# Reordering the last chunk's schedule on the tensor, scalar and vector engines, with the final fc2 moved to an accumulator bank

A Trainium2 kernel in raw Bass, reviewed for correctness before it was run.

## The reference

~~~python
import numpy as np
import jax
import jax.numpy as jnp
def _softmax(x, axis=-1):
    return jax.nn.softmax(x, axis=axis)
def _gelu(x):
    return jax.nn.gelu(x, approximate=True)
def _silu(x):
    return jax.nn.silu(x)
def _sigmoid(x):
    return jax.nn.sigmoid(x)
def _layernorm(x, axis=-1, eps=1e-05):
    m = jnp.mean(x, axis=axis, keepdims=True)
    v = jnp.var(x, axis=axis, keepdims=True)
    return (x - m) / jnp.sqrt(v + eps)
def _scatter_add(tgt, idx, src, axis=0):
    return tgt.at[idx].add(src)
def _segment_sum(src, seg, n):
    return jax.ops.segment_sum(src, seg, n)
kernel_name = 'mk_dlrm_tower_d1_rec_r8_86a3d9'
def setup_inputs(seed: int=0):
    np.random.seed(seed)
    _w = jnp.asarray
    def _rec_inputs():
        import jax
        import jax.numpy as jnp
        _tk = jax.random.key(seed)
        dense_ctx = jax.random.normal(jax.random.fold_in(_tk, 190), (2048, 16), jnp.float32)
        ids = jnp.stack([jax.random.randint(jax.random.fold_in(_tk, 200 + f), (2048,), 0, v, jnp.int32) for f, v in enumerate([1000, 125000, 1000, 1250, 12500, 1250, 12500, 1250, 1250, 1250, 12500, 1000, 1000, 1000, 1250, 12500, 1250, 1000, 12500, 1000, 1000, 12500, 1250, 1250, 1000, 1000, 1000])], axis=1)
        tbl_0 = 0.05 * jax.random.normal(jax.random.fold_in(_tk, 500 + 0), (1000, 128), jnp.float32)
        tbl_1 = 0.05 * jax.random.normal(jax.random.fold_in(_tk, 500 + 1), (125000, 128), jnp.float32)
        tbl_2 = 0.05 * jax.random.normal(jax.random.fold_in(_tk, 500 + 2), (1000, 128), jnp.float32)
        tbl_3 = 0.05 * jax.random.normal(jax.random.fold_in(_tk, 500 + 3), (1250, 128), jnp.float32)
        tbl_4 = 0.05 * jax.random.normal(jax.random.fold_in(_tk, 500 + 4), (12500, 128), jnp.float32)
        tbl_5 = 0.05 * jax.random.normal(jax.random.fold_in(_tk, 500 + 5), (1250, 128), jnp.float32)
        tbl_6 = 0.05 * jax.random.normal(jax.random.fold_in(_tk, 500 + 6), (12500, 128), jnp.float32)
        tbl_7 = 0.05 * jax.random.normal(jax.random.fold_in(_tk, 500 + 7), (1250, 128), jnp.float32)
        tbl_8 = 0.05 * jax.random.normal(jax.random.fold_in(_tk, 500 + 8), (1250, 128), jnp.float32)
        tbl_9 = 0.05 * jax.random.normal(jax.random.fold_in(_tk, 500 + 9), (1250, 128), jnp.float32)
        tbl_10 = 0.05 * jax.random.normal(jax.random.fold_in(_tk, 500 + 10), (12500, 128), jnp.float32)
        tbl_11 = 0.05 * jax.random.normal(jax.random.fold_in(_tk, 500 + 11), (1000, 128), jnp.float32)
        tbl_12 = 0.05 * jax.random.normal(jax.random.fold_in(_tk, 500 + 12), (1000, 128), jnp.float32)
        tbl_13 = 0.05 * jax.random.normal(jax.random.fold_in(_tk, 500 + 13), (1000, 128), jnp.float32)
        tbl_14 = 0.05 * jax.random.normal(jax.random.fold_in(_tk, 500 + 14), (1250, 128), jnp.float32)
        tbl_15 = 0.05 * jax.random.normal(jax.random.fold_in(_tk, 500 + 15), (12500, 128), jnp.float32)
        tbl_16 = 0.05 * jax.random.normal(jax.random.fold_in(_tk, 500 + 16), (1250, 128), jnp.float32)
        tbl_17 = 0.05 * jax.random.normal(jax.random.fold_in(_tk, 500 + 17), (1000, 128), jnp.float32)
        tbl_18 = 0.05 * jax.random.normal(jax.random.fold_in(_tk, 500 + 18), (12500, 128), jnp.float32)
        tbl_19 = 0.05 * jax.random.normal(jax.random.fold_in(_tk, 500 + 19), (1000, 128), jnp.float32)
        tbl_20 = 0.05 * jax.random.normal(jax.random.fold_in(_tk, 500 + 20), (1000, 128), jnp.float32)
        tbl_21 = 0.05 * jax.random.normal(jax.random.fold_in(_tk, 500 + 21), (12500, 128), jnp.float32)
        tbl_22 = 0.05 * jax.random.normal(jax.random.fold_in(_tk, 500 + 22), (1250, 128), jnp.float32)
        tbl_23 = 0.05 * jax.random.normal(jax.random.fold_in(_tk, 500 + 23), (1250, 128), jnp.float32)
        tbl_24 = 0.05 * jax.random.normal(jax.random.fold_in(_tk, 500 + 24), (1000, 128), jnp.float32)
        tbl_25 = 0.05 * jax.random.normal(jax.random.fold_in(_tk, 500 + 25), (1000, 128), jnp.float32)
        tbl_26 = 0.05 * jax.random.normal(jax.random.fold_in(_tk, 500 + 26), (1000, 128), jnp.float32)
        _rk = jax.random.fold_in(_tk, 7)
        W_top1 = 0.0161733 * jax.random.normal(jax.random.fold_in(_tk, 801), (3823, 512), jnp.float32)
        W_top2 = 0.0441942 * jax.random.normal(jax.random.fold_in(_tk, 802), (512, 256), jnp.float32)
        W_top3 = 0.0625 * jax.random.normal(jax.random.fold_in(_tk, 803), (256, 1), jnp.float32)
        b_top1 = jnp.zeros((512,), jnp.float32)
        b_top2 = jnp.zeros((256,), jnp.float32)
        return (dense_ctx, ids, tbl_0, tbl_1, tbl_2, tbl_3, tbl_4, tbl_5, tbl_6, tbl_7, tbl_8, tbl_9, tbl_10, tbl_11, tbl_12, tbl_13, tbl_14, tbl_15, tbl_16, tbl_17, tbl_18, tbl_19, tbl_20, tbl_21, tbl_22, tbl_23, tbl_24, tbl_25, tbl_26, W_top1, b_top1, W_top2, b_top2, W_top3)
    dense_ctx, ids, tbl_0, tbl_1, tbl_2, tbl_3, tbl_4, tbl_5, tbl_6, tbl_7, tbl_8, tbl_9, tbl_10, tbl_11, tbl_12, tbl_13, tbl_14, tbl_15, tbl_16, tbl_17, tbl_18, tbl_19, tbl_20, tbl_21, tbl_22, tbl_23, tbl_24, tbl_25, tbl_26, W_top1, b_top1, W_top2, b_top2, W_top3 = _rec_inputs()
    def _L0_rec_setup():
        import jax, jax.numpy as jnp
        import numpy as np
        NUM_FEATURES = 27
        FEATURE_DIM = 128
        BATCH = 2048
        _TRIU_I, _TRIU_J = np.triu_indices(NUM_FEATURES, k=1)
        key = jax.random.key(seed)
        embeddings = jax.random.normal(key, (BATCH, NUM_FEATURES, FEATURE_DIM), dtype=jnp.float32)
        return {'embeddings': embeddings}
    _L0_rec_all = _L0_rec_setup()
    _L0_rec_in = {k: v for k, v in _L0_rec_all.items() if k in ()}
    del _L0_rec_all
    return {'dense_ctx': dense_ctx, 'ids': ids, 'tbl_0': tbl_0, 'tbl_1': tbl_1, 'tbl_2': tbl_2, 'tbl_3': tbl_3, 'tbl_4': tbl_4, 'tbl_5': tbl_5, 'tbl_6': tbl_6, 'tbl_7': tbl_7, 'tbl_8': tbl_8, 'tbl_9': tbl_9, 'tbl_10': tbl_10, 'tbl_11': tbl_11, 'tbl_12': tbl_12, 'tbl_13': tbl_13, 'tbl_14': tbl_14, 'tbl_15': tbl_15, 'tbl_16': tbl_16, 'tbl_17': tbl_17, 'tbl_18': tbl_18, 'tbl_19': tbl_19, 'tbl_20': tbl_20, 'tbl_21': tbl_21, 'tbl_22': tbl_22, 'tbl_23': tbl_23, 'tbl_24': tbl_24, 'tbl_25': tbl_25, 'tbl_26': tbl_26, 'W_top1': W_top1, 'b_top1': b_top1, 'W_top2': W_top2, 'b_top2': b_top2, 'W_top3': W_top3}
def reference(dense_ctx, ids, tbl_0, tbl_1, tbl_2, tbl_3, tbl_4, tbl_5, tbl_6, tbl_7, tbl_8, tbl_9, tbl_10, tbl_11, tbl_12, tbl_13, tbl_14, tbl_15, tbl_16, tbl_17, tbl_18, tbl_19, tbl_20, tbl_21, tbl_22, tbl_23, tbl_24, tbl_25, tbl_26, W_top1, b_top1, W_top2, b_top2, W_top3):
    import jax
    import jax.numpy as jnp
    def _L0_rec_ref(embeddings):
        import jax, jax.numpy as jnp
        import numpy as np
        NUM_FEATURES = 27
        FEATURE_DIM = 128
        BATCH = 2048
        _TRIU_I, _TRIU_J = np.triu_indices(NUM_FEATURES, k=1)
        B = embeddings.shape[0]
        interactions = jnp.einsum('bfd,bgd->bfg', embeddings, embeddings)
        flat_interactions = interactions[:, _TRIU_I, _TRIU_J]
        flat_embeddings = embeddings.reshape(B, -1)
        return jnp.concatenate([flat_embeddings, flat_interactions], axis=1)
    e = jnp.stack([tbl_0[ids[:, 0]], tbl_1[ids[:, 1]], tbl_2[ids[:, 2]], tbl_3[ids[:, 3]], tbl_4[ids[:, 4]], tbl_5[ids[:, 5]], tbl_6[ids[:, 6]], tbl_7[ids[:, 7]], tbl_8[ids[:, 8]], tbl_9[ids[:, 9]], tbl_10[ids[:, 10]], tbl_11[ids[:, 11]], tbl_12[ids[:, 12]], tbl_13[ids[:, 13]], tbl_14[ids[:, 14]], tbl_15[ids[:, 15]], tbl_16[ids[:, 16]], tbl_17[ids[:, 17]], tbl_18[ids[:, 18]], tbl_19[ids[:, 19]], tbl_20[ids[:, 20]], tbl_21[ids[:, 21]], tbl_22[ids[:, 22]], tbl_23[ids[:, 23]], tbl_24[ids[:, 24]], tbl_25[ids[:, 25]], tbl_26[ids[:, 26]]], axis=1)
    z = _L0_rec_ref(e)
    z = z.reshape(z.shape[0], -1)
    h = jnp.concatenate([z, dense_ctx], axis=1)
    h = jnp.maximum(h @ W_top1 + b_top1, 0.0)
    h = jnp.maximum(h @ W_top2 + b_top2, 0.0)
    y = h @ W_top3
    return y
_drawn_inputs = setup_inputs
def setup_inputs(seed=0):
    import zlib
    import numpy as np
    out = dict(_drawn_inputs(seed))
    spreads = {'b_top1': (0.0, 0.1), 'b_top2': (0.0, 0.1)}
    factors = {}
    for name, (base, spread) in spreads.items():
        noise = np.random.default_rng([zlib.crc32(name.encode()), seed]).standard_normal(out[name].shape)
        drawn = base * np.exp(spread * noise) if base else spread * noise
        out[name] = jnp.asarray(drawn.astype(out[name].dtype))
    for name, factor in factors.items():
        out[name] = (out[name] * factor).astype(out[name].dtype)
    return out
~~~

## The kernel before

This version passed the check below.

~~~python
from contextlib import ExitStack
import numpy as np
import concourse.bass as bass
from concourse import mybir
F32 = mybir.dt.float32
F32R = mybir.dt.float32r
ALU = mybir.AluOpType
ACT = mybir.ActivationFunctionType
P = 128
NF = 27
BATCH, DENSE, H1, H2 = 2048, 16, 512, 256
NC = BATCH // P
NPAIR = NF * (NF - 1) // 2
SHIFTS = NPAIR // NF
TAIL = NPAIR + DENSE + 1
KT = -(-TAIL // P)
KLAST = TAIL - (KT - 1) * P
NK = NF + KT
NT = NK + H2 * (H1 // P) // H1
GROUP = 4
NG = -(-NF // GROUP)
FP = 32
Q = P // FP
QUADS = P // (Q * Q)
SLOTS = 18
AHEAD = 6
STAGE = 4
def features(g):
    return range(g * GROUP, min((g + 1) * GROUP, NF))
def mlp_tower(nc, t, out):
    ids = t["ids"].rearrange("(c p) f -> c p f", p=P)
    dense = t["dense_ctx"].rearrange("(c t j) d -> c j t d", t=FP, j=Q)
    with ExitStack() as ctx:
        def sb(name, shape, dt=F32):
            return ctx.enter_context(nc.sbuf_tensor(name, shape, dt))
        def psum(name, shape):
            return ctx.enter_context(nc.psum_tensor(name, shape, F32))
        def sem(name):
            return ctx.enter_context(nc.semaphore(name))
        w1h = sb("w1_high", [P, NK, H1], F32R)
        w1l = sb("w1_low", [P, NK, H1], F32R)
        xs = [sb(f"x_split{i}", [P, 2, P, FP], F32R) for i in range(2)]
        rows = sb("rows", [P, SLOTS, P])
        AW = (NF + SHIFTS) * NF
        arena = sb("arena", [P, max(AW + NF * FP, STAGE * H1)])
        w_stage = arena[:, 0:STAGE * H1].rearrange("p (s n) -> p s n", s=STAGE)
        d_feat = arena[:, 0:NF * FP].rearrange("p (g t) -> p g t", t=FP)
        full = arena[:, 0:AW].rearrange("p (g f) -> p g f", f=NF)
        d_samp = arena[:, AW:AW + NF * FP].rearrange("p (g f) -> p g f", f=FP)
        h1 = arena[:, AW:AW + H1]
        h2 = arena[:, AW:AW + H2]
        packed = sb("packed", [P, KT * P])
        th = sb("turned_high", [P, H1 // P, P], F32R)
        tl = sb("turned_low", [P, H1 // P, P], F32R)
        w2h = sb("w2_high", [P, H1 // P, H2], F32R)
        w2l = sb("w2_low", [P, H1 // P, H2], F32R)
        b2 = sb("b2", [P, H2])
        w3 = sb("w3", [P, H2])
        ident = sb("ident", [P, P])
        idx = [sb(f"idx{i}", [P, NF], t["ids"].dtype) for i in range(2)]
        y = sb("y", [P, NC])
        yt = arena[0:NC, AW:AW + P]
        acc = [psum(f"acc{i}", [P, H1]) for i in range(2)]
        xt = psum("x_turned_bank", [P, GROUP, P])
        gram = [psum(f"gram{i}", [P, Q, 2, P]) for i in range(2)]
        misc = psum("misc", [P, H1])
        misc_turn = misc[:, :].rearrange("p (k b) -> p k b", b=P)
        gathered = [sem(f"gathered{s}") for s in range(SLOTS)]
        idx_in = [sem(f"idx_in{i}") for i in range(2)]
        w_in = [sem(f"w_in{s}") for s in range(STAGE)]
        w_high, w_low = sem("w_high"), sem("w_low")
        ident_in, consts_in, cleared = sem("ident_in"), sem("consts_in"), sem("cleared")
        dense_in, slots_freed = sem("dense_in"), sem("slots_freed")
        x_turned, x_high, x_low = sem("x_turned"), sem("x_high"), sem("x_low")
        gram_done, gram_read = sem("gram_done"), sem("gram_read")
        gram_half = sem("gram_half")
        d_turned, full_done, pack_done = sem("d_turned"), sem("full_done"), sem("pack_done")
        pair_turned, pair_high, pair_low = sem("pair_turned"), sem("pair_high"), sem("pair_low")
        acc_done, h1_done = sem("acc_done"), sem("h1_done")
        h1_turned, h1t_high, h1t_low = sem("h1_turned"), sem("h1t_high"), sem("h1t_low")
        fc2_done, h2_done, y_done = sem("fc2_done"), sem("h2_done"), sem("y_done")
        y_turned, y_copied, stored = sem("y_turned"), sem("y_copied"), sem("stored")
        CONSTS = 2 * 16
        def tile_rows(k):
            return KLAST if k == NK - 1 else P
        def weights_before(g):
            return range((g - 1) * GROUP + AHEAD if g else 0, min(g * GROUP + AHEAD, NT))
        def split_tile(k):
            n = tile_rows(k)
            if k < NK:
                return w1h[0:n, k, :], w1l[0:n, k, :]
            ks = slice((k - NK) * (H1 // H2), (k - NK + 1) * (H1 // H2))
            return [w[:, ks, :].rearrange("p k n -> p (k n)") for w in (w2h, w2l)]
        def slot_of(par, f):
            n = par * NF + f
            return n % SLOTS, n // SLOTS
        USES = 2 * NF // SLOTS
        block = ctx.enter_context(nc.Block())
        @block.sync
        def _(sp):
            def load_ids(m, par, c):
                sp.dma_start(idx[par][:, :], ids[c]).then_inc(idx_in[par], 16)
            def load_dense(c):
                for j in range(Q):
                    sp.dma_start(packed[FP * j:FP * j + FP, NPAIR:NPAIR + DENSE],
                                 dense[c, j]).then_inc(dense_in, 16)
            load_ids(0, 0, 0)
            sp.dma_start(ident[:, :], t["ident"]).then_inc(ident_in, 16)
            load_ids(0, 1, 1)
            w2_tiles = t["W_top2"].rearrange("(t k p) n -> t p k n", p=P, k=H1 // H2)
            for k in range(NT):
                n, stage, a = tile_rows(k), w_stage[:, k % STAGE], (k - NF) * P
                if k >= STAGE:
                    sp.wait_ge(w_low, k - STAGE + 1)
                if k < NF:
                    sp.dma_start(stage, t["w1"][k * P:(k + 1) * P]).then_inc(w_in[k % STAGE], 16)
                elif k < NK:
                    sp.dma_start(stage[0:n], t["w1_tail"][a:a + n]).then_inc(w_in[k % STAGE], 16)
                else:
                    sp.dma_start(stage.rearrange("p (k n) -> p k n", n=H2), w2_tiles[k - NK]).then_inc(w_in[k % STAGE], 16)
            sp.dma_start(b2[:, :], t["b_top2"].to_broadcast([P, H2])).then_inc(consts_in, 16)
            sp.dma_start(w3[:, :], t["W_top3"].to_broadcast([P, H2])).then_inc(consts_in, 16)
            sp.wait_ge(cleared, 1)
            load_dense(0)
            def chunk(m, par, last=False):
                c = 2 * m + par
                if not last:
                    sp.wait_ge(x_turned, (c + 1) * NF)
                    load_ids(m, par, c + 2)
                if not (last and par == 1):
                    sp.wait_ge(pair_turned, c + 1)
                    load_dense(c + 1)
            with sp.Fori(0, NC // 2 - 1) as m:
                for par in range(2):
                    chunk(m, par)
            for par in range(2):
                chunk(NC // 2 - 1, par, last=True)
            sp.wait_ge(y_copied, 1)
            sp.dma_start(out.rearrange("(c p) o -> c (p o)", p=P), yt).then_inc(stored, 16)
            sp.wait_ge(stored, 16)
        @block.gpsimd
        def _(pool):
            def gathers(m, par, first=False):
                pool.wait_ge(idx_in[par], 16 * (m + 1))
                for f in range(NF):
                    slot, _ = slot_of(par, f)
                    n = par * NF + f - SLOTS
                    if n >= 0 or not first:
                        pool.wait_ge(x_turned, m * (2 * NF) + n + 1)
                    if not first:
                        pool.sem_inc(slots_freed, 1)
                    nc.gpsimd.indirect_dma_start(
                        rows[:, slot, :], None, t[f"tbl_{f}"],
                        bass.IndirectOffsetOnAxis(ap=idx[par][:, f:f + 1], axis=0),
                    ).then_inc(gathered[slot], 16)
            for par in range(2):
                gathers(0, par, first=True)
            with pool.Fori(1, NC // 2) as m:
                for par in range(2):
                    gathers(m, par)
        @block.tensor
        def _(pe):
            def turn(m, par, f):
                slot, use = slot_of(par, f)
                pe.wait_ge(gathered[slot], (m * USES + use + 1) * 16)
                if f % GROUP == 0 and not (isinstance(m, int) and m == 0 and par == 0 and f == 0):
                    pe.wait_ge(x_low, (m * 2 + par) * NG + f // GROUP)
                nc.tensor.transpose(xt[:, f % GROUP, :], rows[:, slot, :], ident[:, :]).then_inc(x_turned, 1)
            def turn_group(m, par, g):
                for f in features(g):
                    turn(m, par, f)
            def fc1(m, par, fs, first=False):
                for f in fs:
                    if f == 0 and not first:
                        pe.wait_ge(h1_done, m * 2 + par - 1)
                    if f % GROUP == 0:
                        pe.wait_ge(x_low, (m * 2 + par) * NG + f // GROUP + 1)
                    if first and par == 0:
                        pe.wait_ge(w_low, f + 1)
                    xh, xl = xs[par][:, 0, :, f], xs[par][:, 1, :, f]
                    nc.tensor.matmul(acc[par][:, :], xh, w1h[:, f, :], start=f == 0, stop=False)
                    nc.tensor.matmul(acc[par][:, :], xh, w1l[:, f, :], start=False, stop=False)
                    nc.tensor.matmul(acc[par][:, :], xl, w1h[:, f, :], start=False, stop=False)
            def grams(m, par, q):
                if isinstance(m, int) and m == 0 and par == 0 and q < 2:
                    pe.wait_ge(cleared, 1)
                else:
                    pe.wait_ge(gram_read, (m * 2 + par) * QUADS + q - 1)
                for i in range(Q):
                    s = (q * Q + i) * Q
                    mm = nc.tensor.matmul(gram[q % 2][:, i, :, :], xs[par][:, 0, s:s + Q, :],
                                          xs[par][:, :, s:s + Q, :], start=True, stop=True)
                mm.then_inc(gram_done, 1)
            def turn_pairs(m, par, c):
                pe.wait_ge(pack_done, c + 1)
                pe.wait_ge(dense_in, (c + 1) * (Q * 16))
                if not (isinstance(c, int) and c == 0):
                    pe.wait_ge(h2_done, c)
                for k in range(KT):
                    tr = nc.tensor.transpose(misc_turn[:, k, :], packed[:, k * P:(k + 1) * P], ident[:, :])
                tr.then_inc(pair_turned, 1)
            def fc1_pairs(m, par, c):
                pe.wait_ge(pair_high, c + 1)
                if isinstance(c, int) and c == 0:
                    pe.wait_ge(w_low, NK)
                size = [P] * (KT - 1) + [KLAST]
                for k, n in enumerate(size):
                    nc.tensor.matmul(acc[par][:, :], th[0:n, k, :], w1h[0:n, NF + k, :], start=False, stop=False)
                    nc.tensor.matmul(acc[par][:, :], th[0:n, k, :], w1l[0:n, NF + k, :], start=False, stop=False)
                pe.wait_ge(pair_low, c + 1)
                for k, n in enumerate(size):
                    mm = nc.tensor.matmul(acc[par][:, :], tl[0:n, k, :], w1h[0:n, NF + k, :],
                                          start=False, stop=k == KT - 1)
                mm.then_inc(acc_done, 1)
            def turn_h1(c):
                pe.wait_ge(h1_done, c + 1)
                for k in range(H1 // P):
                    tr = nc.tensor.transpose(misc_turn[:, k, :], h1[:, k * P:(k + 1) * P], ident[:, :])
                tr.then_inc(h1_turned, 1)
            def fc2(c):
                pe.wait_ge(h1t_low, c + 1)
                if isinstance(c, int) and c == 0:
                    pe.wait_ge(w_low, NT)
                for k in range(H1 // P):
                    nc.tensor.matmul(misc[:, 0:H2], th[:, k, :], w2h[:, k, :], start=k == 0, stop=False)
                    nc.tensor.matmul(misc[:, 0:H2], th[:, k, :], w2l[:, k, :], start=False, stop=False)
                for k in range(H1 // P):
                    mm = nc.tensor.matmul(misc[:, 0:H2], tl[:, k, :], w2h[:, k, :], start=False, stop=k == H1 // P - 1)
                mm.then_inc(fc2_done, 1)
            def before(m, par):
                return (m, 0) if par else (m - 1, 1)
            def chunk(m, par, first=False, last=False):
                c = 2 * m + par
                pm, pp = before(m, par)
                for g in range(NG):
                    fs = features(g)
                    turn_group(*((m, par, g + 1) if g + 1 < NG else (m, 1, 0) if par == 0 else (m + 1, 0, 0)))
                    if g == 0 and not first:
                        turn_h1(c - 2)
                    if g < QUADS // 2:
                        grams(pm, pp, 2 * g)
                    fc1(m, par, fs[:1] if g == 6 else fs[:2], first)
                    if g == 6:
                        fc1_pairs(pm, pp, c - 1)
                    if g < QUADS // 2:
                        grams(pm, pp, 2 * g + 1)
                    if g == 1 and not first:
                        fc2(c - 2)
                    fc1(m, par, fs[1:] if g == 6 else fs[2:], first)
                    if g == 5:
                        turn_pairs(pm, pp, c - 1)
            def first_chunk():
                turn_group(0, 0, 0)
                for g in range(NG):
                    fs, ahead = list(features(g)), list(features(g + 1)) if g + 1 < NG else []
                    for f in ahead[:2]:
                        turn(0, 0, f)
                    fc1(0, 0, fs[:1], first=True)
                    for f in ahead[2:]:
                        turn(0, 0, f)
                    fc1(0, 0, fs[1:], first=True)
                turn_group(0, 1, 0)
            def last_chunk():
                m, c = NC // 2 - 1, NC - 1
                turn_group(m, 1, 1)
                turn_h1(c - 2)
                for q in range(QUADS):
                    grams(m, 0, q)
                    fc1(m, 1, [q])
                    if q in (1, 3, 5):
                        turn_group(m, 1, (q + 3) // 2)
                    if q == 4:
                        fc2(c - 2)
                fc1(m, 1, [8])
                turn_group(m, 1, 5)
                fc1(m, 1, [9, 10])
                turn_group(m, 1, 6)
                fc1(m, 1, [11, 12, 13])
                turn_pairs(m, 0, c - 1)
                fc1(m, 1, [14, 15])
                fc1_pairs(m, 0, c - 1)
                grams(m, 1, 0)
                fc1(m, 1, [16])
                grams(m, 1, 1)
                turn_h1(c - 1)
                grams(m, 1, 2)
                fc1(m, 1, [17])
                grams(m, 1, 3)
                fc1(m, 1, [18])
                grams(m, 1, 4)
                fc2(c - 1)
                grams(m, 1, 5)
                fc1(m, 1, [19])
                grams(m, 1, 6)
                fc1(m, 1, [20])
                grams(m, 1, 7)
                fc1(m, 1, range(21, NF))
                turn_pairs(m, 1, c)
                fc1_pairs(m, 1, c)
                turn_h1(c)
                fc2(c)
            pe.wait_ge(ident_in, 16)
            first_chunk()
            chunk(0, 1, first=True)
            with pe.Fori(1, NC // 2 - 1) as m:
                for par in range(2):
                    chunk(m, par)
            chunk(NC // 2 - 1, 0)
            last_chunk()
            pe.wait_ge(y_done, NC)
            nc.tensor.transpose(misc[0:NC, 0:P], y[:, :], ident[:, :]).then_inc(y_turned, 1)
        @block.scalar
        def _(act):
            def high(m, par, g):
                n = len(features(g))
                a = g * GROUP
                act.wait_ge(x_turned, (m * 2 + par) * NF + a + n)
                nc.scalar.copy(xs[par][:, 0, :, a:a + n].rearrange("p s f -> p f s"), xt[:, 0:n, :]).then_inc(x_high, 1)
            def w_split(k):
                act.wait_ge(w_in[k % STAGE], 16 * (k // STAGE + 1))
                nc.scalar.copy(split_tile(k)[0], w_stage[0:tile_rows(k), k % STAGE, :]).then_inc(w_high, 1)
            def half_high(c, q):
                act.wait_ge(gram_done, c * QUADS + q + 1)
                if q == 0:
                    if isinstance(c, int) and c == 0:
                        act.wait_ge(w_low, NT)
                    else:
                        act.wait_ge(pack_done, c)
                for j in range(Q):
                    a = FP * j
                    d = d_feat[a:a + FP, :, q * Q:(q + 1) * Q].rearrange("p g t -> p t g")
                    ins = nc.scalar.mul(d, gram[q % 2][a:a + FP, :, 0, a:a + NF], 0.5)
                ins.then_inc(gram_half, 1)
            def pack(c):
                act.wait_ge(full_done, 2 * (c + 1))
                if not (isinstance(c, int) and c == 0):
                    act.wait_ge(pair_turned, c)
                diagonals = bass.AP(full.tensor, full.offset + NF, [list(full.ap[0]), [NF, SHIFTS], [NF + 1, NF]])
                nc.scalar.copy(packed[:, 0:NPAIR].rearrange("p (k f) -> p k f", f=NF), diagonals).then_inc(pack_done, 1)
            def pairs_high(c):
                act.wait_ge(pair_turned, c + 1)
                nc.scalar.copy(th[:, 0:KT, :].rearrange("p k (t j) -> p k j t", j=Q),
                               misc_turn[:, 0:KT, :].rearrange("p k (j t) -> p k j t", j=Q)).then_inc(pair_high, 1)
            def relu1(par, c):
                act.wait_ge(acc_done, c + 1)
                nc.scalar.activation(h1, acc[par][:, :], ACT.Relu).then_inc(h1_done, 1)
            def h1_copy(c):
                act.wait_ge(h1_turned, c + 1)
                nc.scalar.copy(th[:, :, :], misc_turn).then_inc(h1t_high, 1)
            def chunk(m, par, first=False):
                c = 2 * m + par
                for g in range(NG):
                    high(*((m, par, g + 1) if g + 1 < NG else (m, 1, 0) if par == 0 else (m + 1, 0, 0)))
                    if g == 0 and not first:
                        h1_copy(c - 2)
                    if g < QUADS // 2:
                        half_high(c - 1, 2 * g)
                        half_high(c - 1, 2 * g + 1)
                    if g == 4:
                        pack(c - 1)
                    if g == 5:
                        pairs_high(c - 1)
                    if g == 6:
                        relu1(1 - par, c - 1)
            def first_chunk():
                for g in range(NG + 1):
                    for k in weights_before(g):
                        w_split(k)
                    high(*((0, 0, g) if g < NG else (0, 1, 0)))
            def last_chunk():
                m, c = NC // 2 - 1, NC - 1
                high(m, 1, 1)
                h1_copy(c - 2)
                for q in range(QUADS):
                    half_high(c - 1, q)
                    if q in (1, 3, 5):
                        high(m, 1, (q + 3) // 2)
                high(m, 1, 5)
                pack(c - 1)
                high(m, 1, 6)
                pairs_high(c - 1)
                relu1(0, c - 1)
                half_high(c, 0)
                half_high(c, 1)
                h1_copy(c - 1)
                for q in range(2, QUADS):
                    half_high(c, q)
                pack(c)
                pairs_high(c)
                relu1(1, c)
                h1_copy(c)
            first_chunk()
            chunk(0, 1, first=True)
            with act.Fori(1, NC // 2 - 1) as m:
                for par in range(2):
                    chunk(m, par)
            chunk(NC // 2 - 1, 0)
            last_chunk()
        @block.vector
        def _(dve):
            def low(m, par, g):
                n = len(features(g))
                a = g * GROUP
                dve.wait_ge(x_high, (m * 2 + par) * NG + g + 1)
                nc.vector.tensor_tensor(xs[par][:, 1, :, a:a + n].rearrange("p s f -> p f s"), xt[:, 0:n, :],
                                        xs[par][:, 0, :, a:a + n].rearrange("p s f -> p f s").bitcast(F32),
                                        ALU.subtract).then_inc(x_low, 1)
            def w_split(k):
                n = tile_rows(k)
                dve.wait_ge(w_high, k + 1)
                whole, (high, low_part) = w_stage[0:n, k % STAGE, :], split_tile(k)
                nc.vector.tensor_tensor(low_part, whole, high.bitcast(F32), ALU.subtract).then_inc(w_low, 1)
            def add_low(c, q):
                dve.wait_ge(gram_half, c * QUADS + q + 1)
                for j in range(Q):
                    a = FP * j
                    d = d_feat[a:a + FP, :, q * Q:(q + 1) * Q].rearrange("p g t -> p t g")
                    ins = nc.vector.tensor_tensor(d, gram[q % 2][a:a + FP, :, 1, a:a + NF], d, ALU.add)
                ins.then_inc(gram_read, 1)
            def fill_full(c):
                dve.wait_ge(gram_read, (c + 1) * QUADS)
                if not (isinstance(c, int) and c == 0):
                    dve.wait_ge(h2_done, c)
                    dve.wait_ge(y_done, c)
                nc.vector.transpose(d_samp.rearrange("p g f -> p (g f)"), d_feat.rearrange("p g t -> p (g t)")).then_inc(d_turned, 1)
                dve.wait_ge(d_turned, c + 1)
                for a, n in ((0, NF), (NF, SHIFTS)):
                    nc.vector.tensor_tensor(full[:, a:a + n, :], d_samp[:, 0:n, 0:NF],
                                            d_samp[:, 0:NF, 0:n].rearrange("p f g -> p g f"),
                                            ALU.add).then_inc(full_done, 1)
            def pairs_low(c):
                dve.wait_ge(pair_high, c + 1)
                nc.vector.tensor_tensor(tl[:, 0:KT, :].rearrange("p k (t j) -> p k j t", j=Q),
                                        misc_turn[:, 0:KT, :].rearrange("p k (j t) -> p k j t", j=Q),
                                        th[:, 0:KT, :].rearrange("p k (t j) -> p k j t", j=Q).bitcast(F32),
                                        ALU.subtract).then_inc(pair_low, 1)
            def h1_low(c):
                dve.wait_ge(h1t_high, c + 1)
                nc.vector.tensor_tensor(tl[:, :, :], misc_turn, th[:, :, :].bitcast(F32), ALU.subtract).then_inc(h1t_low, 1)
            def result(c):
                dve.wait_ge(fc2_done, c + 1)
                if isinstance(c, int) and c == 0:
                    dve.wait_ge(consts_in, CONSTS)
                nc.vector.tensor_tensor(h2, misc[:, 0:H2], b2[:, :], ALU.add).then_inc(h2_done, 1)
                dve.wait_ge(h2_done, c + 1)
                col = y[:, c:c + 1] if isinstance(c, int) else y[:, bass.ds(c, 1)]
                nc.vector.scalar_tensor_tensor(h2, h2, 0.0, w3[:, :], ALU.max, ALU.mult, accum_out=col).then_inc(y_done, 1)
            def chunk(m, par, first=False):
                c = 2 * m + par
                for g in range(NG):
                    low(*((m, par, g + 1) if g + 1 < NG else (m, 1, 0) if par == 0 else (m + 1, 0, 0)))
                    if g == 0 and not first:
                        h1_low(c - 2)
                    if g < QUADS // 2:
                        add_low(c - 1, 2 * g)
                        add_low(c - 1, 2 * g + 1)
                    if g == 1 and not first:
                        result(c - 2)
                    if g == 4:
                        fill_full(c - 1)
                    if g == 5:
                        pairs_low(c - 1)
            def first_chunk():
                for g in range(NG + 1):
                    for k in weights_before(g):
                        w_split(k)
                    low(*((0, 0, g) if g < NG else (0, 1, 0)))
            def last_chunk():
                m, c = NC // 2 - 1, NC - 1
                low(m, 1, 1)
                h1_low(c - 2)
                for q in range(QUADS):
                    add_low(c - 1, q)
                    if q in (1, 3, 5):
                        low(m, 1, (q + 3) // 2)
                    if q == 4:
                        result(c - 2)
                low(m, 1, 5)
                fill_full(c - 1)
                low(m, 1, 6)
                pairs_low(c - 1)
                for q in range(QUADS):
                    add_low(c, q)
                    if q == 1:
                        h1_low(c - 1)
                    if q == 4:
                        result(c - 1)
                fill_full(c)
                pairs_low(c)
                h1_low(c)
                result(c)
            for x in xs:
                for part in range(2):
                    nc.vector.memset(x[:, part, :, NF:FP].bitcast(F32), 0.0)
            nc.vector.memset(packed[:, NPAIR + DENSE:TAIL], 1.0)
            nc.vector.memset(packed[:, TAIL:], 0.0).then_inc(cleared, 1)
            first_chunk()
            chunk(0, 1, first=True)
            with dve.Fori(1, NC // 2 - 1) as m:
                for par in range(2):
                    chunk(m, par)
            chunk(NC // 2 - 1, 0)
            last_chunk()
            dve.wait_ge(y_turned, 1)
            nc.vector.tensor_copy(yt, misc[0:NC, 0:P]).then_inc(y_copied, 1)
def kernel(**inputs):
    import numpy as _np
    import concourse.bacc as _bacc
    from concourse import mybir as _mybir
    from concourse.bass_utils import run_bass_kernel_spmd as _run
    nc = _bacc.Bacc("TRN2", target_bir_lowering=False, num_devices=1, dynamic_dma_scratch_size=6144)
    given = {k: _np.ascontiguousarray(v) for k, v in inputs.items()}
    w1 = given.pop("W_top1")
    b1 = given.pop("b_top1")
    at = {}
    for i, j in zip(*_np.triu_indices(NF, k=1)):
        at[int(i), int(j)] = len(at)
    order = [at[min(f, (f + k) % NF), max(f, (f + k) % NF)] for k in range(1, SHIFTS + 1) for f in range(NF)]
    pair_rows = w1[NF * P:NF * P + NPAIR][_np.array(order)]
    given["w1"] = w1[:NF * P]
    given["w1_tail"] = _np.concatenate([pair_rows, w1[NF * P + NPAIR:], b1[None, :]], axis=0)
    given["b_top2"] = given["b_top2"].reshape(1, H2)
    given["W_top3"] = given["W_top3"].reshape(1, H2)
    given["ident"] = _np.eye(P, dtype=_np.float32)
    arrays, tensors = {}, {}
    for name, a in given.items():
        a = _np.ascontiguousarray(a)
        arrays[f"in_{name}_dram"] = a
        tensors[name] = nc.dram_tensor(f"in_{name}_dram", a.shape, _mybir.dt.from_np(a.dtype), kind="ExternalInput").ap()
    out = nc.dram_tensor("out_0_dram", (BATCH, 1), F32, kind="ExternalOutput").ap()
    mlp_tower(nc, tensors, out)
    r = _run(nc, [arrays], core_ids=[0])
    return r.results[0]["out_0_dram"]
~~~

## The change

The last batch chunk has no successor to hide its tail behind, so the change reorders its work on PE, ACT and DVE. Chunk 14's pair, h1 and fc2 stages now finish before chunk 15's Gram products begin, and some of the remaining fc1 matmuls are spread between those products. The very last fc2 accumulates into the idle `acc[0]` bank instead of `misc`. It can therefore start its high-part matmuls as soon as `h1t_high` arrives, while DVE still reads `misc` for the low part.

~~~diff
--- before.py
+++ after.py
@@ -216,17 +216,21 @@
                 pe.wait_ge(h1_done, c + 1)
                 for k in range(H1 // P):
                     tr = nc.tensor.transpose(misc_turn[:, k, :], h1[:, k * P:(k + 1) * P], ident[:, :])
                 tr.then_inc(h1_turned, 1)
-            def fc2(c):
-                pe.wait_ge(h1t_low, c + 1)
+            def fc2(c, bank=misc):
+                pe.wait_ge(h1t_high, c + 1)
+                if bank is misc:
+                    pe.wait_ge(h1t_low, c + 1)
                 if isinstance(c, int) and c == 0:
                     pe.wait_ge(w_low, NT)
                 for k in range(H1 // P):
-                    nc.tensor.matmul(misc[:, 0:H2], th[:, k, :], w2h[:, k, :], start=k == 0, stop=False)
-                    nc.tensor.matmul(misc[:, 0:H2], th[:, k, :], w2l[:, k, :], start=False, stop=False)
+                    nc.tensor.matmul(bank[:, 0:H2], th[:, k, :], w2h[:, k, :], start=k == 0, stop=False)
+                    nc.tensor.matmul(bank[:, 0:H2], th[:, k, :], w2l[:, k, :], start=False, stop=False)
+                if bank is not misc:
+                    pe.wait_ge(h1t_low, c + 1)
                 for k in range(H1 // P):
-                    mm = nc.tensor.matmul(misc[:, 0:H2], tl[:, k, :], w2h[:, k, :], start=False, stop=k == H1 // P - 1)
+                    mm = nc.tensor.matmul(bank[:, 0:H2], tl[:, k, :], w2h[:, k, :], start=False, stop=k == H1 // P - 1)
                 mm.then_inc(fc2_done, 1)
             def before(m, par):
                 return (m, 0) if par else (m - 1, 1)
             def chunk(m, par, first=False, last=False):
@@ -266,40 +270,36 @@
                 turn_h1(c - 2)
                 for q in range(QUADS):
                     grams(m, 0, q)
                     fc1(m, 1, [q])
-                    if q in (1, 3, 5):
-                        turn_group(m, 1, (q + 3) // 2)
+                    if q == 1:
+                        turn_group(m, 1, 2)
+                    if q == 3:
+                        fc2(c - 2)
                     if q == 4:
-                        fc2(c - 2)
-                fc1(m, 1, [8])
+                        turn_group(m, 1, 3)
+                fc1(m, 1, [8, 9])
+                turn_group(m, 1, 4)
+                fc1(m, 1, [10, 11])
+                turn_pairs(m, 0, c - 1)
+                fc1(m, 1, [12])
+                fc1_pairs(m, 0, c - 1)
+                fc1(m, 1, [13])
+                turn_h1(c - 1)
                 turn_group(m, 1, 5)
-                fc1(m, 1, [9, 10])
+                fc1(m, 1, [14, 15])
+                fc2(c - 1)
                 turn_group(m, 1, 6)
-                fc1(m, 1, [11, 12, 13])
-                turn_pairs(m, 0, c - 1)
-                fc1(m, 1, [14, 15])
-                fc1_pairs(m, 0, c - 1)
-                grams(m, 1, 0)
-                fc1(m, 1, [16])
-                grams(m, 1, 1)
-                turn_h1(c - 1)
-                grams(m, 1, 2)
-                fc1(m, 1, [17])
-                grams(m, 1, 3)
-                fc1(m, 1, [18])
-                grams(m, 1, 4)
-                fc2(c - 1)
-                grams(m, 1, 5)
-                fc1(m, 1, [19])
-                grams(m, 1, 6)
-                fc1(m, 1, [20])
-                grams(m, 1, 7)
-                fc1(m, 1, range(21, NF))
+                fc1(m, 1, [16, 17])
+                for q in range(QUADS):
+                    grams(m, 1, q)
+                    if q % 2:
+                        fc1(m, 1, [18 + q // 2])
+                fc1(m, 1, range(18 + QUADS // 2, NF))
                 turn_pairs(m, 1, c)
                 fc1_pairs(m, 1, c)
                 turn_h1(c)
-                fc2(c)
+                fc2(c, acc[0])
             pe.wait_ge(ident_in, 16)
             first_chunk()
             chunk(0, 1, first=True)
             with pe.Fori(1, NC // 2 - 1) as m:
@@ -372,19 +372,18 @@
                 high(m, 1, 1)
                 h1_copy(c - 2)
                 for q in range(QUADS):
                     half_high(c - 1, q)
-                    if q in (1, 3, 5):
-                        high(m, 1, (q + 3) // 2)
-                high(m, 1, 5)
+                    if q in (1, 4):
+                        high(m, 1, 2 + q // 4)
                 pack(c - 1)
-                high(m, 1, 6)
+                high(m, 1, 4)
                 pairs_high(c - 1)
                 relu1(0, c - 1)
-                half_high(c, 0)
-                half_high(c, 1)
                 h1_copy(c - 1)
-                for q in range(2, QUADS):
+                high(m, 1, 5)
+                high(m, 1, 6)
+                for q in range(QUADS):
                     half_high(c, q)
                 pack(c)
                 pairs_high(c)
                 relu1(1, c)
@@ -436,13 +435,13 @@
                                         ALU.subtract).then_inc(pair_low, 1)
             def h1_low(c):
                 dve.wait_ge(h1t_high, c + 1)
                 nc.vector.tensor_tensor(tl[:, :, :], misc_turn, th[:, :, :].bitcast(F32), ALU.subtract).then_inc(h1t_low, 1)
-            def result(c):
+            def result(c, bank=misc):
                 dve.wait_ge(fc2_done, c + 1)
                 if isinstance(c, int) and c == 0:
                     dve.wait_ge(consts_in, CONSTS)
-                nc.vector.tensor_tensor(h2, misc[:, 0:H2], b2[:, :], ALU.add).then_inc(h2_done, 1)
+                nc.vector.tensor_tensor(h2, bank[:, 0:H2], b2[:, :], ALU.add).then_inc(h2_done, 1)
                 dve.wait_ge(h2_done, c + 1)
                 col = y[:, c:c + 1] if isinstance(c, int) else y[:, bass.ds(c, 1)]
                 nc.vector.scalar_tensor_tensor(h2, h2, 0.0, w3[:, :], ALU.max, ALU.mult, accum_out=col).then_inc(y_done, 1)
             def chunk(m, par, first=False):
@@ -470,26 +469,25 @@
                 low(m, 1, 1)
                 h1_low(c - 2)
                 for q in range(QUADS):
                     add_low(c - 1, q)
-                    if q in (1, 3, 5):
-                        low(m, 1, (q + 3) // 2)
-                    if q == 4:
+                    if q == 3:
                         result(c - 2)
+                    if q in (1, 4):
+                        low(m, 1, 2 + q // 4)
+                fill_full(c - 1)
+                low(m, 1, 4)
+                pairs_low(c - 1)
+                h1_low(c - 1)
                 low(m, 1, 5)
-                fill_full(c - 1)
+                result(c - 1)
                 low(m, 1, 6)
-                pairs_low(c - 1)
                 for q in range(QUADS):
                     add_low(c, q)
-                    if q == 1:
-                        h1_low(c - 1)
-                    if q == 4:
-                        result(c - 1)
                 fill_full(c)
                 pairs_low(c)
                 h1_low(c)
-                result(c)
+                result(c, acc[0])
             for x in xs:
                 for part in range(2):
                     nc.vector.memset(x[:, part, :, NF:FP].bitcast(F32), 0.0)
             nc.vector.memset(packed[:, NPAIR + DENSE:TAIL], 1.0)
~~~

## The check

The check is the build for the chip, then a run in the instruction-level simulator with its race detector on. The run must end, and the outputs must be finite and agree with the reference within bounds. The ways it can end:

A. it passes
B. a data race: two accesses to the same memory (SBUF, PSUM or DRAM) that nothing orders, a PSUM bank conflict among them
C. a semaphore race: a wait that different increments can meet, or an increment or clear that is not ordered with a wait and can change what the wait sees
D. deadlock or hang: instructions wait on each other for ever, whether the build finds the cycle, the simulator stops, or the run times out
E. NaN or inf turns up in an output or on the way
F. wrong values: finite, but they differ from the reference by more than the check allows
G. a read of memory that was never written or still holds another tile's data, or an access out of bounds
H. the build refuses the kernel: no space, an operand or instruction that the hardware rules do not allow, or a check of the builder such as low-precision accumulation
I. the chip stops the program with an error

## The review, before the run

All changes fall in `last_chunk` (m=7, c=15) and in `fc2` and `result` (the `bank` argument, and an `h1t_high` wait in `fc2`). Apart from that wait in `fc2`, the loops and the SP and Pool programs are unchanged.

**xs[1], read by the chunk-15 Grams (least trusted).** `grams(m, 1, q)` reads `xs[par][:, :, s:s + Q, :]`, which covers all 32 feature columns, high and low. Columns 24..26 are written by ACT `high(7,1,6)` and DVE `low(7,1,6)`, which brings `x_low` to 15*7+7 = 112. `grams` itself waits only on `gram_read`, so the split must be ordered by some earlier PE wait.

- Steady state: `fc1` at f=24 waits `x_low` for group 6 before the next chunk's Grams.
- Old last chunk: `fc1_pairs(m, 0, c - 1)` stood directly before `grams(m, 1, 0)`. DVE ran `low(m, 1, 6)` before `pairs_low(c - 1)`, so `pair_low >= 15` implied that group 6 was split.
- New last chunk: DVE runs `pairs_low(14)`, `h1_low(14)`, `low(5)`, `result(14)`, `low(6)`. The `pair_low` wait no longer covers group 6.

The nearest PE waits on `h1t_low`, `x_low` and `gram_read` up to `grams(7,1,1)` are these:

- `fc2(14)` waits `h1t_low >= 15`, which is before low(5).
- `turn(24)` waits `x_low >= 105+6 = 111`, which covers group 5 only.
- `fc1` at f=16 waits `x_low >= 110`; f=17 waits for nothing.
- `grams(7,1,0)` waits `gram_read >= 119`, from add_low(14,6). `grams(7,1,1)` waits 120, from add_low(14,7). Both additions precede low(6) on DVE.

Nothing on PE waits for `x_low >= 112` or `x_high >= 112` between turning features 24..26 and these two Grams. Only `grams(7,1,2)`, with `gram_read >= 121` from add_low(15,0), follows low(6). The explicit group-6 wait comes later still, at `fc1` f=24.

So q=0 and q=1 read `xs[1]` samples 0..31 while ACT and DVE may still be writing columns 24..26. If PE got there first it would read chunk 13's finite leftovers. The six fc1 matmuls for features 16 and 17 give some delay but no ordering. DVE must also finish `result(14)` before low(6).

**misc.**
- turn_h1(13), fc2(13) and result(13) run in order, and turn_pairs(14) waits `h2_done >= 14`.
- turn_h1(14) waits `h1_done >= 15`, which follows acc_done and pair_low, so both pair readers are finished.
- turn_pairs(15) waits `h2_done >= 15`. Safe.

**acc[0] for the final fc2.** Its last reader is relu1(0,14). turn_h1(14) already waited `h1_done >= 15`. DVE's `h1_low(15)` reads `misc`, a different bank. `result(c, acc[0])` waits `fc2_done >= 16`. Safe.

**th and tl.**
- h1_copy(14) follows turn_h1(14), which follows fc1_pairs(14).
- pairs_high(15) follows turn_pairs(15), which PE issues after fc2(14).
- fc2's split waits cover th through `h1t_high` and tl through `h1t_low`. Safe.

**arena aliases (h1, h2, d_samp; d_feat, full).**
- fill_full(14) waits `h2_done` and `y_done >= 14`.
- relu1(14) follows pair_low, so d_samp has been consumed.
- result(14) writes h2 only after fc2(14), so turn_h1(14) has read h1.
- half_high(15,0) waits `pack_done >= 15`. Safe.

**xt.** Each new group waits for the previous group's low part, and all three engines keep groups 1..6 in order. Safe.

**Deadlock.** The chain low4, pairs_low(14), relu1(14), turn_h1(14), h1_copy and h1_low(14), turn 5, fc2(14), result(14), turn 6, low6 has no back edge. result(13) follows add_low(14,3), and PE issues fc2(13) after grams(7,0,3). No cycle.

**Counts.** Every `then_inc` still fires as often as before: x_low reaches 112, gram_read 128, fc2_done, h2_done and y_done 16.

**Shapes, build, numerics.** `bank[:, 0:H2]` fits one bank. The matmul terms are unchanged.

Chances: A 6, B 87, C 1, D 2, E 0.5, F 2.5, G 0.5, H 0.4, I 0.1.

Forecast: B.

## The result

The version failed with a data race.

~~~text
RaceCondition: Single-core race (core 0)
WRITE(x_split1) without proper synchronization with prior op READ(x_split1) which is PE instruction #2602, but this WRITE is only synchronized with PE instructions through #2595.
Prior Instruction I-2188 :  PE Matmult wait:S[gram_read]>=119 out=[dt.float32@gram0_set:[[1024, 128], [1, 256]]] in=[dt.float32r@x_split1_set:[[8192, 128], [4096, 2], [1, 128]], dt.float32r@x_split1_set:[[8192, 128], [1, 128]]] start_tensor_calc=True stop_tensor_calc=True tile_size=(128, 128) tile_position=(0, 0) 
Current Instruction I-2783 : ACT TensorCopy wait:S[x_turned]>=432 out=[dt.float32r@x_split1_set+24:[[8192, 128], [1, 3], [32, 128]]] in=[dt.float32@x_turned_bank_set:[[512, 128], [1, 384]]]  update:S[x_high]++1
~~~

## The repair

A later version passed the same check. Against the failing version:

~~~diff
--- before.py
+++ after.py
@@ -290,6 +290,7 @@
                 fc2(c - 1)
                 turn_group(m, 1, 6)
                 fc1(m, 1, [16, 17])
+                pe.wait_ge(x_low, NC * NG)
                 for q in range(QUADS):
                     grams(m, 1, q)
                     if q % 2:
~~~

## Why

**What the message names.** The ACT write waits `S[x_turned]>=432` and lands at `x_split1_set+24` with three columns. In `high`, the wait is `(m * 2 + par) * NF + a + n`. For chunk 15, group 6, that is 15*27 + 24 + 3 = 432, so this is `high(m, 1, 6)` of the last chunk.

The PE read waits `S[gram_read]>=119`. In `grams`, the wait is `(m * 2 + par) * QUADS + q - 1`, which gives 15*8 + 0 - 1 = 119. It is the first matmul of `grams(m, 1, 0)`, and its moving operand reads a run of 128 contiguous elements in each of the high and low parts, that is four samples of 32 feature columns. Columns 24..26 of those samples in the high part are among what ACT writes.

**Why nothing orders them.** The write is ordered after the last transpose of `turn_group(m, 1, 6)`, through `x_turned`. In PE code that transpose is followed by `fc1(m, 1, [16, 17])`, six matmuls, and then the Gram. Seven instructions after #2595 is #2602, the pair of numbers that the message prints.

In the other direction, a Gram must wait until group 6 is split. `grams` has no such wait; it waits only on `gram_read`. The nearest PE waits on `x_low` and `gram_read` are these:

- `turn` of feature 24 waits `x_low` for 15*7 + 6 = 111, which is group 5.
- `fc1` of feature 16 waits 15*7 + 4 + 1 = 110, and feature 17 has no wait.
- `grams(m, 1, 0)` and `grams(m, 1, 1)` wait `gram_read` for 119 and 120. Those come from `add_low(c - 1, q)`, which DVE runs before `low(m, 1, 6)`.

**What the change took away.** Before it, `fc1_pairs(m, 0, c - 1)` stood directly before `grams(m, 1, 0)` and waited for `pair_low`. DVE ran `low(m, 1, 6)` ahead of `pairs_low(c - 1)`, so that wait also covered group 6. The new DVE order puts `pairs_low(c - 1)`, `h1_low(c - 1)` and `result(c - 1)` ahead of `low(m, 1, 6)`. The new PE order puts the Grams directly after features 16 and 17. The explicit group-6 wait, in `fc1` at feature 24, comes after all eight Grams in both versions.

The message calls the Gram's read the prior operation. A Gram that reads first takes what chunk 13 left in columns 24..26.

**The repair.** Its single line, `pe.wait_ge(x_low, NC * NG)`, stands before the Gram loop and waits for 16*7 = 112. The 112th increment of `x_low` is `low(m, 1, 6)`, which itself waits `x_high` for 15*7 + 6 + 1 = 112. Both the ACT write of the high part and the DVE write of the low part are therefore finished before any chunk-15 Gram. This is a cure: it adds the missing read-after-write dependency.

It closes no cycle. The transposes of group 6 and `fc2(c - 1)`, which DVE needs before `low(m, 1, 6)`, stand earlier in PE order.

The move of the last `fc2` to `acc[0]`, the earlier `h1` work and the rest of the reordering are unchanged in the version that passed, so none of them had to be undone; the fault was that the reordering dropped the group-6 dependency without replacing it.

**Not settled.** The run stopped at one pair of instructions. By the code, the later matmuls of `grams(m, 1, 0)`, those of `grams(m, 1, 1)` and the DVE write of the low part are exposed in the same way, but no message shows them. How far the outputs would have been off is not shown either (not run).

## On a chip

By the code, yes: no semaphore holds the first two chunk-15 Grams back until group 6 is split, and the Trainium skill's architecture overview says that engines run in parallel and that unsynchronised access to the same memory is a real hazard. Where PE arrives first, the pair products of features 24..26 for up to 32 samples would use chunk 13's finite values and come out silently wrong. How often that order would occur on a chip is not shown.

## The review in hindsight

The review was right in both the place and the letter. The step that decided it was asking what had ordered the chunk-15 Grams behind the group-6 split, given that "`grams` itself waits only on `gram_read`". It found the answer in the old neighbouring wait on `pair_low`, together with the old DVE order, and saw that "The `pair_low` wait no longer covers group 6."

It then listed the remaining PE waits that bear on the split (`h1t_low` at 15, `x_low` at 111 and 110, `gram_read` at 119 and 120) and showed that every one could be met before `low(m, 1, 6)`. It also separated delay from order: the six matmuls of features 16 and 17 "give some delay but no ordering". The message confirms the instruction pair, the wait of 119 and the gap of those six matmuls. No step of its argument is contradicted by the run.

## What to carry to other kernels

When a hand-synchronised schedule is reordered, list for each consumer which wait actually proves that its inputs are written; it may be another stage's wait, which, as here, holds through the producer engine's program order. Moving either the borrowed wait or the producer can break that proof without touching any semaphore count. For a stage that reads a whole buffer written group by group, check after any move which wait before its first read covers the last group, for every engine that writes the buffer.
